# A change to a kernel

A Trainium2 kernel in raw Bass. Each change is traced through the code before it is run; then its result is given, and at the end why.

## The inputs

From the reference program:

~~~python
kernel_name = 'mk_decoder_postln_d2_seqx_r8_2ffb65'
~~~

The reference program's inputs, by name, type and shape:

~~~text
x: float32 [2, 256, 512]
ctx_4096: float32 [2, 512, 512]
mask_1x1xSxS2_ff0: float32 [1, 1, 256, 512]
L0_attn_wq: float32 [4096, 512]
L0_attn_wk: float32 [1024, 512]
L0_attn_wv: float32 [1024, 512]
L0_attn_wo: float32 [512, 4096]
L0_xattn_x1_scale: float32 [1]
L0_xattn_x1_zp: float32 [1]
L0_xattn_x2_scale: float32 [1]
L0_xattn_x2_zp: float32 [1]
L0_ffn_W_res: float32 [16, 512]
L0_ffn_W_pre: float32 [4, 512]
L0_ffn_W_post: float32 [4, 512]
L0_ffn_H_res_base: float32 [4, 4]
L0_ffn_H_pre_base: float32 [4]
L0_ffn_H_post_base: float32 [4]
L0_ffn_gate: float32 [1]
L0_ffn_W_branch: float32 [128, 128]
L1_attn_Wq: float32 [4096, 512]
L1_attn_Wk: float32 [1024, 512]
L1_attn_Wv: float32 [1024, 512]
L1_attn_Wo: float32 [512, 4096]
L1_attn_Wg: float32 [4096, 512]
L1_attn_Win: float32 [32, 512]
L1_attn_dt_bias: float32 [32]
L1_attn_A_log_bias: float32 [32]
L1_attn_gnorm_w: float32 [128]
L1_xattn_Wq: float32 [4096, 512]
L1_xattn_Wk: float32 [1024, 512]
L1_xattn_Wv: float32 [1024, 512]
L1_xattn_Wo: float32 [512, 4096]
L1_xattn_q_norm_w: float32 [128]
L1_xattn_k_norm_w: float32 [128]
L1_ffn_weight: float32 [512, 512]
L1_ffn_bias: float32 [512]
L1_ffn_lora_A: float32 [3, 16, 512]
L1_ffn_lora_B: float32 [3, 512, 16]
L1_ffn_lora_start_indices: int32 [4]
~~~

## The kernel

This version passes the check below. Parts that the changes do not touch are left out, as marked.

~~~python
from contextlib import ExitStack
import math
import concourse.bass as bass
from concourse import mybir
F32 = mybir.dt.float32
F32R = mybir.dt.float32r
BF16 = mybir.dt.bfloat16
I32 = mybir.dt.int32
ALU = mybir.AluOpType
ACT = mybir.ActivationFunctionType
AX = mybir.AxisListType
P = 128
B, L, D = 2, 256, 512
T = B * L
NT = T // P
KC = D // P
C = 512
CT = C // P
HD = 128
NG, GH = 8, 4
# ... lines 21 to 27 left out
STREAMS = 4
LORA, RANK = 3, 16
ROUND = 12582912.0
def decoder_kernel(nc, a, out):
    sems = {}
    with ExitStack() as ctx:
        address = {}
        def sb(name, shape, dt=F32):
            address[name] = -(-nc.sbuf_base // 32) * 32
            return ctx.enter_context(nc.sbuf_tensor(name, shape, dt))
        def over(name, shape, host, skip=0):
            return nc.alloc_sbuf_tensor_at(name, shape, F32R, offset=address[host] + skip)
        def sem(name):
            if name not in sems:
                sems[name] = ctx.enter_context(nc.semaphore(name))
            return sems[name]
        def due(value):
            return not isinstance(value, int) or value > 0
        x = sb("x", [P, NT, D])
        xT = sb("xT", [P, KC, T])
        wq = [sb(f"wq{i}", [P, KC, GH * HD]) for i in range(2)]
        wkv = [sb(f"wkv{i}", [P, KC, 2 * HD]) for i in range(2)]
        wo = [sb(f"wo{i}", [P, GH, D]) for i in range(2)]
        wg = [sb(f"wg{i}", [P, KC, GH * HD]) for i in range(2)]
        qT = [sb(f"qT{i}", [P, GH, T]) for i in range(2)]
        kT = [sb(f"kT{i}", [P, B * C]) for i in range(2)]
        v = [sb(f"v{i}", [P, B * CT, HD]) for i in range(2)]
        attT = [sb(f"attT{i}", [P, GH, T]) for i in range(2)]
# ... lines 56 to 60 left out
        identb = sb("identb", [P, P], BF16)
# ... lines 62 to 71 left out
        bank = [ctx.enter_context(nc.psum_tensor(f"bank{i}", [P, 512], F32)) for i in range(8)]
# ... lines 73 to 88 left out
        cols = sb("cols", [P, 10, NG * GH])
# ... lines 90 to 93 left out
        ones = sb("ones", [P, P])
        dvec = sb("dvec", [P, 4])
        yss = [sb(f"yss{i}", [P, 3, GH]) for i in range(2)]
        amask = sb("amask", [P, 2, C])
# ... lines 98 to 101 left out
        low = sb("low", [64, T])
# ... lines 103 to 107 left out
        def groups(engine, body, count=NG):
            for g in range(2):
                body(g, g)
            with engine.Fori(1, count // 2) as i:
                for p in range(2):
                    body(2 * i + p, p)
        def piped_groups(engine, body):
            for g in range(2):
                body(g, g, False)
            with engine.Fori(1, NG // 2 - 1) as i:
                for p in range(2):
                    body(2 * i + p, p, False)
            for g in range(NG - 2, NG):
                body(g, g % 2, g == NG - 1)
        def rope_psum_copies(eng, l, g, j, src):
# ... lines 123 to 127 left out
            eng.activation(tmp[2 + j % 2][64:128, :], src[0:64, :], ACT.Copy).then_inc(sem(f"{l}_unproj"), 1)
        def rope_sin_part(eng, l, g, j):
            eng.wait_ge(sem(f"{l}_unproj"), 5 * g + j + 1)
            if due(5 * g + j - 1):
                eng.wait_ge(sem(f"{l}_rope"), 5 * g + j - 1)
            eng.tensor_tensor(halves(tmp[4 + j % 2]), halves(tmp[2 + j % 2]), per_batch(sin),
                              ALU.mult).then_inc(sem(f"{l}_sinp"), 1)
# ... lines 135 to 144 left out
        def per_batch(t):
            return t[:, :].unsqueeze(1).broadcast_to([P, B, L])
        def product(eng, dst, lhs, rhs, start, stop):
            (a_high, a_low), (b_high, b_low) = lhs, rhs
# ... lines 149 to 154 stand in the diff
            if done:
                last.then_inc(sem(done), 1)
        def out_mm(eng, l, p, dst, t, heads, cnt=None):
            for h in heads:
                last = eng.matmul(dst[:, :], attT[p][:, h, t * P:(t + 1) * P], wo[p][:, h, :],
                                  start=(h == 0), stop=(h == GH - 1))
            if heads[-1] == GH - 1:
                last.then_inc(sem(f"{l}_out"), 1)
        def residual_add(eng, l, g, t, src):
            eng.wait_ge(sem(f"{l}_out"), 4 * g + t + 1)
# ... lines 165 to 167 left out
        OUT_BANKS = [3, 4, 1, 0]
        def load_group(sp, l, g, p, extra=(), before=()):
            for name, per in before:
                sp.wait_ge(sem(name), per * (NG - 1 + g))
            for name, dst, src, used, per in (("wkv", wkv, a[f"{l}_wkv"], "kvdone", 1),
                                              ("wq", wq, a[f"{l}_wq"], "proj", 5), *extra,
                                              ("wo", wo, a[f"{l}_wo"], "out", 4)):
                if due(per * (g - 1)):
# ... lines 176 to 190 stand in the diff
                    for c in range(KC):
                        last = pe.matmul(bank[2][:, t * P:(t + 1) * P], xT[:, c, t * P:(t + 1) * P],
# ... lines 193 to 205 stand in the diff
                    if due(8 * g + s - 1):
                        pe.wait_ge(sem("l0_scaled"), 8 * g + s - 1)
                    pe.wait_ge(sem("l0_rope"), 5 * g + 2 + h)
                    k0 = kT[p][:, b * L:b * L + P]
# ... lines 210 to 217 left out
                def turn_probs(s):
# ... lines 219 to 223 left out
                    for at in (0, P, 2 * P):
                        done = pe.transpose(dst[:, at:at + P], src[:, at:at + P], ident[:, :])
                    done.then_inc(sem("l0_turn"), 1)
                def values(s):
                    h, b = s // B, s % B
                    dst = bank[7 if s % 2 == 0 else 2]
# ... lines 230 to 236 stand in the diff
                    pe.matmul(dst[:, P:L], v[p][:, 2 * b + 1, :], pt[:, L:L + P], start=False, stop=True,
                              skip_group_check=True).then_inc(sem("l0_value"), 1)
                def pair(step, h):
                    step(B * h)
                    step(B * h + 1)
# ... lines 242 to 263 left out
                pair(values, 2)
# ... lines 265 to 282 stand in the diff
                query(0, 0, h)
            piped_groups(nc.tensor, body)
        def l0_scalar(act):
# ... lines 286 to 291 left out
            def body(g, p, last):
                def exps(s):
# ... lines 294 to 296 left out
                    for n, (at, to) in enumerate(((0, P), (P, 3 * P))):
                        done = act.activation(prob[s % 2][:, 0, at:to], logit[s % 2][:, 0, at:to], ACT.Exp,
                                              bias=rmax[s % 2][:, n:n + 1],
                                              accum_out=rsum[s % 2][:, n:n + 1])
                    done.then_inc(sem("l0_exp"), 1)
                def turned(s):
# ... lines 303 to 305 left out
                    act.activation(probT[s % 2][:, :, :].rearrange("p a b -> p (a b)")[:, 0:3 * P],
                                   bank[5 + s % 2][:, 0:3 * P], ACT.Copy).then_inc(sem("l0_turned"), 1)
# ... lines 308 to 314 stand in the diff
                    step(B * h + 1)
                n = None if last else g + 1
                pair(exps, 0)
                if not last:
                    rope_psum_copies(act, "l0", n, 0, bank[0])
                pair(turned, 0)
# ... lines 321 to 328 stand in the diff
                if not last:
                    rope_psum_copies(act, "l0", n, 1, bank[1])
                pair(headed, 1)
# ... lines 332 to 335 left out
                if not last:
                    rope_psum_copies(act, "l0", n, 3, bank[1])
                pair(headed, 2)
                if not last:
# ... lines 340 to 355 stand in the diff
                    dve.wait_ge(sem("l0_score"), 8 * g + s + 1)
# ... lines 357 to 361 left out
                    for n, (at, to) in enumerate(((0, P), (P, 3 * P))):
                        done = dve.tensor_reduce(rmax[s % 2][:, n:n + 1], logit[s % 2][:, 0, at:to], AX.X,
                                                 ALU.max, negate=True)
                    done.then_inc(sem("l0_max"), 1)
                def normalise(s):
# ... lines 367 to 369 left out
                    for n, (at, to) in enumerate(((0, P), (P, 3 * P))):
# ... lines 371 to 376 stand in the diff
                n = None if last else g + 1
                pair(maxima, 0)
                pair(normalise, 0)
                pair(maxima, 1)
                if not last:
                    if due(8 * (n - 1)):
# ... lines 383 to 398 stand in the diff
                if isinstance(g, int) and g == 1:
# ... lines 400 to 405 stand in the diff
            piped_groups(nc.vector, body)
        TURN_BANKS = [5, 6, 7, 2]
        def ln_vector(dve, n, after=None):
# ... lines 409 to 418 left out
            for t in range(NT):
                dve.tensor_scalar(x[:, t, :], x[:, t, :], mv[:, t, 0:1], lnr[:, 1, t:t + 1],
                                  ALU.subtract, ALU.mult).then_inc(sem("ln_x"), 1)
# ... lines 422 to 432 left out
        def ln_split(dve, n):
            for t in range(NT):
                dve.wait_ge(sem("ln_xT"), NT * n + t + 1)
                cols = slice(t * P, (t + 1) * P)
                dve.tensor_tensor(xT_low[:, :, cols],
                                  bank[TURN_BANKS[t]][:, :].rearrange("p (c t) -> p c t", c=KC),
                                  xT_high[:, :, cols].bitcast(F32), ALU.subtract).then_inc(sem("xT_low"), 1)
        def ln_scalar(act, n, high=None):
# ... lines 441 to 446 left out
        def fake_quant(eng, t, k, done, seen=0):
            s, z, r = quant[:, 2 * k:2 * k + 1], quant[:, 2 * k + 1:2 * k + 2], quant[:, 4 + k:5 + k]
            src, dst = t if isinstance(t, tuple) else (t, t)
            for n, (a0, a1, o0, o1) in enumerate(((r, z, ALU.mult, ALU.add), (0.0, 255.0, ALU.max, ALU.min),
                                                  (ROUND, ROUND, ALU.add, ALU.subtract),
                                                  (z, s, ALU.subtract, ALU.mult))):
                if n:
                    if due(seen + n):
                        eng.wait_ge(sem(done), seen + n)
                eng.tensor_scalar(dst, src if n == 0 else dst, a0, a1, o0, o1).then_inc(sem(done), 1)
        def cross_vector(dve):
            q1 = attT[0]
            for t in range(NT):
                dve.wait_ge(sem("ln_xT"), t + 1)
                cols = slice(t * P, (t + 1) * P)
# ... lines 462 to 466 left out
        def cross_tensor(pe):
            q1 = attT[0]
            pe.wait_ge(sem("quant_c"), B * CT)
# ... lines 470 to 508 left out
        def mix_vector(dve):
# ... lines 510 to 578 left out
            for t in range(NT):
# ... lines 580 to 582 left out
                at = [0] * STREAMS
                for j in range(STREAMS):
# ... lines 585 to 591 left out
                    for i in range(STREAMS):
                        acci = acc[:, i * P:(i + 1) * P]
                        h = hres[:, t, i * 4 + j:i * 4 + j + 1]
                        if due(at[i]):
                            dve.wait_ge(sem("mixed"), at[i])
# ... lines 597 to 604 left out
        def sink_rounds(eng, who, r0, n, h4=None, over_rows=None, over_cols=None):
            for k in range(n):
                for side in range(2):
                    half_step = 2 * (r0 + k) + side
                    factor = zsm[:, 4 + side, :]
                    if who == "pool":
# ... lines 611 to 616 left out
                        else:
                            eng.tensor_tensor(fac[:, side, :], factor, ones[:, 0:16], ALU.mult).then_inc(sem("gathered"), 1)
# ... lines 619 to 663 left out
        def decay(b, blk):
            flat = probT[b][:, :, :].rearrange("p a b -> p (a b)")
# ... lines 666 to 672 stand in the diff
            last.then_inc(sem("dt"), 1)
            pe.wait_ge(sem("dt_vector"), 4)
            for n in range(10):
                src, at = ((row(6), n * P), (row(5), (n - 4) * P), (row(7), (n - 8) * L))[(n >= 4) + (n >= 8)]
# ... lines 677 to 683 stand in the diff
            act.wait_ge(sem("dt_vector"), 2)
# ... lines 685 to 717 left out
        def l1_load_rows(sp, g, p):
            for b in range(B):
# ... lines 720 to 722 left out
                sp.dma_start(grow(b, p), src.unsqueeze(0).broadcast_to([P, GH, L])).then_inc(sem(f"l1_rows{b}{p}"), 16)
        def l1_tensor(pe):
            def body(g, p):
                turn = 8 * (g - p) + 16
# ... lines 727 to 747 left out
                def outputs(b):
                    pe.wait_ge(sem("l1_v"), g + 1)
                    for c in range(2):
                        n = 2 * b + c
                        pe.wait_ge(sem("l1_w"), 6 * g + 3 * b + (1 if c == 0 else 3))
                        if due(4 * g + n - 1):
                            pe.wait_ge(sem("l1_z"), 4 * g + n - 1)
                        for h in range(GH):
                            hs = slice(h * P, (h + 1) * P)
                            last = pe.matmul(bank[6 + c][:, hs], decay(b, c)[:, hs], v[p][:, 2 * b, :],
                                             start=True, stop=(c == 0))
                            if c:
                                last = pe.matmul(bank[6 + c][:, hs], decay(b, 2)[:, hs], v[p][:, 2 * b + 1, :],
                                                 start=False, stop=True)
                        last.then_inc(sem("l1_y"), 1)
# ... lines 763 to 814 left out
        def l1_scalar(act):
            def body(g, p):
# ... lines 817 to 824 left out
                def sigmoid(t):
# ... lines 826 to 829 left out
                    at = 3 * (4 * g + t)
# ... lines 831 to 873 left out
        def l1_gpsimd(pool):
            def body(g, p):
                for j in range(5):
                    rope_sin_part(pool, "l1", g, j)
                for t in range(NT):
                    pool.wait_ge(sem("l1_sig"), 3 * (4 * g + t + 1))
                    pool.tensor_tensor(q2[:, 4 * p + t, :], q2[:, 4 * p + t, :], sig[t % 2][:, :],
                                       ALU.mult).then_inc(sem("l1_sil"), 1)
                for n in range(NT):
                    pool.wait_ge(sem("l1_ymean"), 4 * g + n + 1)
                    if due(4 * g + n - 1):
                        pool.wait_ge(sem("l1_z"), 4 * g + n - 1)
                    pool.tensor_tensor(yss[n % 2][:, 2, :], yss[n % 2][:, 1, :], half[:, :], ALU.pow)\
                        .then_inc(sem("l1_yrms"), 1)
            groups(nc.gpsimd, body)
        def l1_vector(dve):
            def body(g, p):
# ... lines 891 to 932 left out
                dve.tensor_copy(gc[p][:, :, :], cols[:, :, bass.ds(GH * g, GH)]).then_inc(sem("l1_gc"), 1)
# ... lines 934 to 982 left out
        def kv_tensor(pe):
            def body(g, p):
                pe.wait_ge(sem(f"kv_w{p}"), 8 * (g - p) + 16)
                weights = kT[p][:, :].rearrange("p (c n) -> p c n", c=KC)
                for n in range(4):
                    if due(4 * g + n - 1):
                        pe.wait_ge(sem("kv_copied"), 4 * g + n - 1)
                    for i in range(2):
                        t = 2 * n + i
                        for c in range(KC):
                            last = pe.matmul(bank[KV_BANKS[n % 2]][:, i * 256:(i + 1) * 256],
                                             wg[t // CT][:, c, t % CT * P:(t % CT + 1) * P], weights[:, c, :],
                                             start=(c == 0), stop=(c == KC - 1))
                    last.then_inc(sem("kv_proj"), 1)
            for b in range(B):
                pe.wait_ge(sem(f"ld_ctxT{b}"), 16)
            groups(nc.tensor, body)
        def kv_copy(act, unit):
# ... lines 1001 to 1006 left out
            for dst, at in ((logit, 0), (prob, HD)):
                last = act.activation(flat(dst[p])[:, n * 256:(n + 1) * 256].rearrange("p (t c) -> p t c", t=2),
                                      src[:, :, at:at + HD], ACT.Copy)
# ... lines 1010 to 1021 stand in the diff
            def source(name):
                return a[name][bass.ds(g, 1)]
            if first:
                sp.wait_ge(sem("l1_rope"), 5 * NG)
                sp.wait_ge(sem("l1_out"), 4 * (NG - 1 + g))
# ... lines 1027 to 1032 left out
            if due(4 * (g - 1)):
                sp.wait_ge(sem("x_proj"), 4 * (g - 1))
# ... lines 1035 to 1039 left out
            if due(4 * (g - 1)):
                sp.wait_ge(sem("x_out"), 4 * (g - 1))
# ... lines 1042 to 1054 stand in the diff
                    if due(4 * (n - 2) + 3 + h):
                        pe.wait_ge(sem("x_added"), 4 * (n - 2) + 3 + h)
# ... lines 1057 to 1067 stand in the diff
                    last = pe.matmul(bank[(h + 1) % 2][:, t:t + 1], tmp[2 + h % 2][:, t * P:(t + 1) * P],
                                     ones[:, 0:1], start=True, stop=True)
# ... lines 1070 to 1078 left out
            def body(g, p, last_group):
                n, turn = g + 1, 8 * (g - p) + 16
# ... lines 1081 to 1096 left out
                def turn_probs(s):
                    pe.wait_ge(sem("x_norm"), 8 * g + s + 1)
                    for half_ in range(2):
                        if due(16 * g + 2 * (s - 1) + half_ + 1):
                            pe.wait_ge(sem("x_turned"), 16 * g + 2 * (s - 1) + half_ + 1)
                        for kt in range(2):
                            for c in range(2):
                                last = pe.transpose(bank[5 + half_][:, kt * L + c * P:kt * L + (c + 1) * P],
                                                    prob[s % 2][:, c, (2 * half_ + kt) * P:(2 * half_ + kt + 1) * P],
                                                    ident[:, :])
# ... lines 1107 to 1114 stand in the diff
                        last = pe.matmul(bank[VALUE_BANKS[s % 2]][:, 0:L], v[p][:, b * CT + kt, :],
                                         probT[s % 2][:, kt, :], start=(kt == 0), stop=(kt == CT - 1))
# ... lines 1117 to 1125 left out
                pe.wait_ge(sem(f"x_values{p}"), turn)
# ... lines 1127 to 1134 left out
                ahead(query, 3)
                turn_probs(7)
# ... lines 1137 to 1165 stand in the diff
            turn_keys(0, 0)
            piped_groups(nc.tensor, body)
        VALUE_BANKS = [2, 7]
        def x_scalar(act):
# ... lines 1170 to 1177 left out
            def query(n, p, h):
                act.wait_ge(sem("x_proj"), 4 * n + h + 1)
# ... lines 1180 to 1185 left out
                act.activation(qT[p][:, h, :], bank[(h + 1) % 2][:, :], ACT.Copy).then_inc(sem("x_q"), 1)
            def keys_out(n, p):
                for half_ in range(2):
                    act.wait_ge(sem("x_kturn"), 2 * n + half_ + 1)
                    act.activation(kT[p][:, half_ * C:(half_ + 1) * C], bank[5 + half_][:, :], ACT.Copy,
                                   scale=dvec[:, 3:4]).then_inc(sem("x_k"), 1)
            def body(g, p, last_group):
# ... lines 1193 to 1204 left out
                def turned(s):
                    if due(8 * g + s - 1):
                        act.wait_ge(sem("x_value"), 8 * g + s - 1)
                    for half_ in range(2):
                        act.wait_ge(sem("x_turn"), 16 * g + 2 * s + half_ + 1)
                        act.activation(probT[s % 2][:, 2 * half_:2 * half_ + 2, :].rearrange("p a b -> p (a b)"),
                                       bank[5 + half_][:, :], ACT.Copy).then_inc(sem("x_turned"), 1)
                def headed(s):
                    h, b = s // B, s % B
                    if s == 0:
                        if due(4 * g):
                            act.wait_ge(sem("x_out"), 4 * g)
                    act.wait_ge(sem("x_value"), 8 * g + s + 1)
                    act.activation(att_high[:, h, b * L:(b + 1) * L], bank[VALUE_BANKS[s % 2]][:, 0:L],
                                   ACT.Copy).then_inc(sem("x_headed"), 1)
# ... lines 1220 to 1238 left out
            squares(0, 0)
            for h in range(GH):
# ... lines 1241 to 1255 stand in the diff
            split(pool, wq_high[0], wq_low[0], wq[0], x_wq_ready(0))
        def x_gpsimd(pool):
# ... lines 1258 to 1266 left out
            def body(g, p, last_group):
                if not last_group:
                    key_pow(g + 1)
                pool.wait_ge(sem(f"x_wo{p}"), 8 * (g - p) + 16)
                if due(4 * g):
                    pool.wait_ge(sem("x_out"), 4 * g)
                split(pool, wo_high, wo_low[p], wo[p], x_wo_ready(g, last_group))
                if not last_group:
                    query_pow(g + 1, 1 - p, 0)
                    query_pow(g + 1, 1 - p, 1)
                if not isinstance(g, int) or g < NG - 2:
                    if due(8 * (g - p) + 32):
                        pool.wait_ge(sem(f"x_wq{p}"), 8 * (g - p) + 32)
                    split(pool, wq_high[p], wq_low[p], wq[p], x_wq_ready(g + 2))
                if not last_group:
                    query_pow(g + 1, 1 - p, 2)
                    query_pow(g + 1, 1 - p, 3)
# ... lines 1284 to 1287 left out
            pool.wait_ge(sem("l1_gate"), 4 * NG)
# ... lines 1289 to 1292 left out
        def x_vector(dve):
# ... lines 1294 to 1307 left out
            def body(g, p, last_group):
# ... lines 1309 to 1333 left out
                def low(s):
                    h, b = s // B, s % B
# ... lines 1336 to 1342 stand in the diff
                ahead(key_mean)
# ... lines 1344 to 1356 left out
                low(5)
                ahead(query_mean, 3)
                low(6)
# ... lines 1360 to 1366 stand in the diff
            for h in range(GH):
# ... lines 1368 to 1371 left out
        def ffn_tensor(pe):
# ... lines 1373 to 1377 left out
            for t in range(NT):
# ... lines 1379 to 1381 left out
                pe.wait_ge(sem("low"), 2)
# ... lines 1383 to 1392 left out
        def ffn_vector(dve):
            dve.wait_ge(sem("lora"), 1)
            dve.wait_ge(sem("low_ones"), 1)
            for b in range(B):
                dve.tensor_scalar(low[0:NR, b * L:(b + 1) * L], bank[7][0:NR, b * L:(b + 1) * L],
                                  sel[:, b:b + 1], None, ALU.mult).then_inc(sem("low"), 1)
# ... lines 1399 to 1404 left out
        def _(sp):
# ... lines 1406 to 1412 stand in the diff
            for dst, name in ((quant[:, 0:4], "quant"), (base[:, :], "base"), (gate[:, 0:1], "gate")):
                sp.dma_start(dst, a[name].broadcast_to([P, dst.shape[1]])).then_inc(sem("ld_small"), 16)
# ... lines 1415 to 1429 stand in the diff
                load_group(sp, "l1", g, g, (), (("l0_kvdone", 1), ("l0_proj", 5), ("l0_out", 4)))
            kv_sync(sp)
            gate_load = (("wg", wg, a["l1_wg"], "gate", 4),)
            for g in range(2):
                sp.wait_ge(sem("kv_proj"), 4 * NG)
                sp.dma_start(wg[g][:, :, :], a["l1_wg"][g]).then_inc(sem(f"l1_wg{g}"), 16)
            for g in range(2):
                sp.wait_ge(sem(f"kv_out{g}"), 32 * NG // 2)
# ... lines 1438 to 1448 left out
            sp.dma_start(amask[:, :, :], a["amask"]).then_inc(sem("ld_mask"), 16)
# ... lines 1450 to 1452 left out
            sp.wait_ge(sem("x_proj"), 4 * (NG - 1))
            sp.dma_start(wq[0][:, :, :], a["ffn_w"]).then_inc(sem("ld_ffn"), 16)
            for dst, name in ((loraA[:, :, :], "loraA"), (loraB[:, :], "loraB"), (lim[:, :], "lim")):
                sp.dma_start(dst, a[name]).then_inc(sem("ld_ffn"), 16)
            sp.dma_start(starts[:, :], a["starts"].broadcast_to([LORA * RANK, 4])).then_inc(sem("ld_ffn"), 16)
# ... lines 1458 to 1462 left out
        def _(act):
# ... lines 1464 to 1471 left out
            ln_scalar(act, 3, xT_high)
            x_scalar(act)
            ln_scalar(act, 4)
# ... lines 1475 to 1486 stand in the diff
            x_gpsimd_first(pool)
            ln_gpsimd(pool, 3)
            pool.memset(low[:, :], 1.0).then_inc(sem("low_ones"), 1)
            x_gpsimd(pool)
            ln_gpsimd(pool, 4)
            ln_gpsimd(pool, 5)
# ... lines 1493 to 1499 stand in the diff
            ln_tensor(pe, 1)
            mix_tensor(pe)
            kv_tensor(pe)
            pe.wait_ge(sem("kv_copied"), 4 * NG)
            ln_tensor(pe, 2)
# ... lines 1505 to 1517 stand in the diff
            dve.tensor_scalar(gate[:, 1:2], gate[:, 0:1], -1.0, 80.0, ALU.mult, ALU.min).then_inc(sem("quant"), 1)
            l0_vector(dve)
            ln_vector(dve, 0, ("l0_added", 4 * (NG - 1) + 1))
            cross_vector(dve)
# ... lines 1522 to 1528 stand in the diff
            ln_split(dve, 3)
# ... lines 1530 to 1610 left out
~~~

## The check

Each version is built for the chip and then run in the instruction-level simulator with its race detector on. The run must end, and the outputs must be finite and agree with the reference within bounds. A version can fail by a data race, a semaphore race, a deadlock, NaN or inf, wrong values, a read of memory that it has not written, or a refusal by the build. The simulator fills memory that was never written with NaN and refuses most reads of bytes that still belong to an earlier tile.

## Change 1, to the kernel above

~~~diff
--- before.py
+++ after.py
@@ -149,6 +149,27 @@
             eng.matmul(dst, a_high, b_high, start=start, stop=False)
             eng.matmul(dst, a_low, b_high, start=False, stop=False)
             return eng.matmul(dst, a_high, b_low, start=False, stop=stop)
+        def split(pool, high, low, t, ready):
+            one = ones[:, 0:1].broadcast_to([P, t.shape[2]])
+            for c in range(t.shape[1]):
+                last = pool.tensor_tensor(high[:, c, :], t[:, c, :], one, ALU.mult)
+            last.then_inc(sem("split"), 1)
+            pool.wait_ge(sem("split"), ready - 1)
+            for c in range(t.shape[1]):
+                last = pool.tensor_tensor(low[:, c, :], t[:, c, :], high[:, c, :].bitcast(F32), ALU.subtract)
+            last.then_inc(sem("split"), 1)
+        def project_split(eng, dst, w, cols, rhs, done):
+            for c in range(KC):
+                last = product(eng, dst, (w[0][:, c, cols], w[1][:, c, cols]), (rhs[0][c][:, :], rhs[1][c][:, :]),
+                               c == 0, c == KC - 1)
+            last.then_inc(sem(done), 1)
+        def out_split(eng, l, dst, t, heads, w):
+            cols = slice(t * P, (t + 1) * P)
+            for h in heads:
+                last = product(eng, dst[:, :], (att_high[:, h, cols], att_low[:, h, cols]),
+                               (w[0][:, h, :], w[1][:, h, :]), h == 0, h == GH - 1)
+            if heads[-1] == GH - 1:
+                last.then_inc(sem(f"{l}_out"), 1)
         def project(eng, dst, w, cols, rhs, done=None):
             for c in range(KC):
                 last = eng.matmul(dst, w[:, c, cols], rhs[:, c, :], start=(c == 0), stop=(c == KC - 1))
@@ -176,15 +197,32 @@
                     sp.wait_ge(sem(f"{l}_{used}"), per * (g - 1))
                 sp.dma_start(dst[p][:, :, :], src[bass.ds(g, 1)].rearrange("a p c n -> (a p) c n"))\
                   .then_inc(sem(f"{l}_{name}{p}"), 16)
+        att_high = over("att_high", [P, GH, T], "attT0")
+        att_low = over("att_low", [P, GH, T], "attT1")
+        wq_high = [over(f"wq_high{i}", [P, KC, GH * HD], f"wg{i}") for i in range(2)]
+        wq_low = [over(f"wq_low{i}", [P, KC, GH * HD], f"wq{i}") for i in range(2)]
+        wo_low = [over(f"wo_low{i}", [P, GH, D], f"wo{i}") for i in range(2)]
+        l0_wo_high = over("l0_wo_high", [P, GH, D], "wg1")
+        l0_wk = [over(f"l0_wk{i}", [P, KC, HD], f"kT{i}", T * 4) for i in range(2)]
+        l0_xT = ([over(f"l0_xT_high{c}", [P, T], host, at) for c, (host, at) in
+                  enumerate((("sig0", 0), ("sig1", 0), ("amask", 0), ("amask", C * 4)))],
+                 [over(f"l0_xT_low{c}", [P, T], host, C * 4)
+                  for c, host in enumerate(("logit0", "logit1", "prob0", "prob1"))])
+        def l0_wk_ready(n):
+            return 2 if isinstance(n, int) and n == 0 else 6 * n - 2
+        def l0_wo_ready(g, last):
+            return 46 if last else 6 * g + 8
+        L0_SPLIT = 46
         def l0_tensor(pe):
             def loads(n, p):
                 return 8 * (n - p) + 16
             def key(n, p):
-                pe.wait_ge(sem(f"l0_wkv{p}"), loads(n, p))
+                pe.wait_ge(sem("split"), l0_wk_ready(n))
                 if due(5 * n):
                     pe.wait_ge(sem("l0_unproj"), 5 * n)
-                project(pe, bank[0][:, :], wkv[p], slice(0, HD), xT, "l0_proj")
+                project_split(pe, bank[0][:, :], l0_wk, slice(0, HD), l0_xT, "l0_proj")
             def value(n, p):
+                pe.wait_ge(sem(f"l0_wkv{p}"), loads(n, p))
                 if due(8 * (n - 1)):
                     pe.wait_ge(sem("l0_headed"), 8 * (n - 1))
                 for t in range(NT):
@@ -193,13 +231,15 @@
                                          wkv[p][:, c, HD:2 * HD], start=(c == 0), stop=(c == KC - 1))
                 last.then_inc(sem("l0_kvdone"), 1)
             def query(n, p, h):
-                if h == 0:
-                    pe.wait_ge(sem(f"l0_wq{p}"), loads(n, p))
+                if isinstance(n, int) and n == 0:
+                    pe.wait_ge(sem("xT_low"), 2 * KC)
+                else:
+                    pe.wait_ge(sem("split"), 6 * n)
                 if due(5 * n + h):
                     pe.wait_ge(sem("l0_unproj"), 5 * n + h)
-                project(pe, bank[(h + 1) % 2][:, :], wq[p], slice(h * HD, (h + 1) * HD), xT, "l0_proj")
+                project_split(pe, bank[(h + 1) % 2][:, :], (wq_high[0], wq_low[p]),
+                              slice(h * HD, (h + 1) * HD), l0_xT, "l0_proj")
             def body(g, p, last):
-                turn = 8 * (g - p) + 16
                 def scores(s):
                     h, b = s // B, s % B
                     dst = bank[3 + s % 2]
@@ -230,7 +270,7 @@
                     pe.wait_ge(sem("l0_turned"), 8 * g + s + 1)
                     pe.wait_ge(sem("l0_v"), g + 1 if last else g + 2)
                     if due(8 * g + s - 1):
-                        pe.wait_ge(sem("l0_headed"), 8 * g + s - 1)
+                        pe.wait_ge(sem("att_low"), 8 * g + s - 1)
                     pt = probT[s % 2][:, :, :].rearrange("p a b -> p (a b)")
                     pe.matmul(dst[:, 0:L], v[p][:, 2 * b, :], pt[:, 0:L], start=True, stop=False,
                               skip_group_check=True)
@@ -265,18 +305,20 @@
                 if not last:
                     query(n, 1 - p, 3)
                 pair(turn_probs, 3)
-                pe.wait_ge(sem(f"l0_wo{p}"), turn)
+                w = (l0_wo_high, wo_low[p])
+                pe.wait_ge(sem("split"), l0_wo_ready(g, last))
                 pe.wait_ge(sem("l0_scaled"), 8 * g + 8)
-                pe.wait_ge(sem("l0_headed"), 8 * g + 6)
-                out_mm(pe, "l0", p, bank[3], 0, [0, 1, 2])
+                pe.wait_ge(sem("att_low"), 8 * g + 6)
+                out_split(pe, "l0", bank[3], 0, [0, 1, 2], w)
                 pair(values, 3)
-                out_mm(pe, "l0", p, bank[4], 1, [0, 1, 2])
-                pe.wait_ge(sem("l0_headed"), 8 * g + 8)
-                out_mm(pe, "l0", p, bank[3], 0, [3])
-                out_mm(pe, "l0", p, bank[4], 1, [3])
+                out_split(pe, "l0", bank[4], 1, [0, 1, 2], w)
+                pe.wait_ge(sem("att_low"), 8 * g + 8)
+                out_split(pe, "l0", bank[3], 0, [3], w)
+                out_split(pe, "l0", bank[4], 1, [3], w)
                 pe.wait_ge(sem("l0_unproj"), 5 * (g + 2) if not last else 5 * NG)
-                out_mm(pe, "l0", p, bank[1], 2, [0, 1, 2, 3])
-                out_mm(pe, "l0", p, bank[0], 3, [0, 1, 2, 3])
+                out_split(pe, "l0", bank[1], 2, [0, 1, 2, 3], w)
+                out_split(pe, "l0", bank[0], 3, [0, 1, 2, 3], w)
+            pe.wait_ge(sem("xT_low"), KC)
             key(0, 0)
             value(0, 0)
             for h in range(GH):
@@ -308,7 +350,7 @@
                 def headed(s):
                     h, b = s // B, s % B
                     act.wait_ge(sem("l0_value"), 8 * g + s + 1)
-                    act.activation(attT[p][:, h, b * L:(b + 1) * L], bank[7 if s % 2 == 0 else 2][:, 0:L],
+                    act.activation(att_high[:, h, b * L:(b + 1) * L], bank[7 if s % 2 == 0 else 2][:, 0:L],
                                    ACT.Copy).then_inc(sem("l0_headed"), 1)
                 def pair(step, h):
                     step(B * h)
@@ -321,8 +363,8 @@
                 pair(exps, 1)
                 if not last:
                     value(n, 1 - p)
-                if due(4 * (g - 1)):
-                    act.wait_ge(sem("l0_out"), 4 * (g - 1))
+                if due(4 * g):
+                    act.wait_ge(sem("l0_out"), 4 * g)
                 pair(headed, 0)
                 pair(turned, 1)
                 pair(exps, 2)
@@ -340,16 +382,50 @@
                     rope_psum_copies(act, "l0", n, 4, bank[0])
                 pair(turned, 3)
                 pair(headed, 3)
+            act.wait_ge(sem("ld_xT"), 16)
+            for c in range(KC):
+                act.activation(l0_xT[0][c][:, :], xT[:, c, :], ACT.Copy).then_inc(sem("first_high"), 1)
+            act.wait_ge(sem("l0_wq0"), 16)
+            for c in range(KC):
+                act.activation(wq_high[0][:, c, :], wq[0][:, c, :], ACT.Copy).then_inc(sem("first_high"), 1)
             rope_psum_copies(act, "l0", 0, 0, bank[0])
             value(0, 0)
             for h in range(GH):
                 rope_psum_copies(act, "l0", 0, h + 1, bank[(h + 1) % 2])
             piped_groups(nc.scalar, body)
         def l0_gpsimd(pool):
-            def body(g, p):
-                for j in range(5):
-                    rope_sin_part(pool, "l0", g, j)
-            groups(nc.gpsimd, body)
+            def split_keys(n, p, ready):
+                if due(8 * (n - p) + 16):
+                    pool.wait_ge(sem(f"l0_wkv{p}"), 8 * (n - p) + 16)
+                if due(5 * (n - 1) + 1):
+                    pool.wait_ge(sem("l0_proj"), 5 * (n - 1) + 1)
+                split(pool, l0_wk[0], l0_wk[1], wkv[p][:, :, 0:HD], ready)
+            def body(g, p, last):
+                n = g + 1
+                if not last:
+                    if due(8 * (n - (1 - p)) + 16):
+                        pool.wait_ge(sem(f"l0_wq{1 - p}"), 8 * (n - (1 - p)) + 16)
+                    if due(5 * n):
+                        pool.wait_ge(sem("l0_proj"), 5 * n)
+                    split(pool, wq_high[0], wq_low[1 - p], wq[1 - p], 6 * n)
+                    rope_sin_part(pool, "l0", n, 0)
+                pool.wait_ge(sem(f"l0_wo{p}"), 8 * (g - p) + 16)
+                if due(4 * g):
+                    pool.wait_ge(sem("l0_out"), 4 * g)
+                split(pool, l0_wo_high, wo_low[p], wo[p], l0_wo_ready(g, last))
+                if not last:
+                    rope_sin_part(pool, "l0", n, 1)
+                if not isinstance(g, int) or g < NG - 2:
+                    split_keys(g + 2, p, l0_wk_ready(g + 2))
+                if not last:
+                    for j in range(2, 5):
+                        rope_sin_part(pool, "l0", n, j)
+            split_keys(0, 0, l0_wk_ready(0))
+            rope_sin_part(pool, "l0", 0, 0)
+            split_keys(1, 1, l0_wk_ready(1))
+            for j in range(1, 5):
+                rope_sin_part(pool, "l0", 0, j)
+            piped_groups(nc.gpsimd, body)
         def l0_vector(dve):
             def body(g, p, last):
                 def maxima(s):
@@ -371,6 +447,12 @@
                         done = dve.tensor_scalar(prob[s % 2][:, 0, at:to], prob[s % 2][:, 0, at:to],
                                                  rsum[s % 2][:, 2 + n:3 + n], None, ALU.mult)
                     done.then_inc(sem("l0_norm"), 1)
+                def rest(s):
+                    h, b = s // B, s % B
+                    dve.wait_ge(sem("l0_headed"), 8 * g + s + 1)
+                    at = (slice(None), h, slice(b * L, (b + 1) * L))
+                    dve.tensor_tensor(att_low[at], bank[7 if s % 2 == 0 else 2][:, 0:L],
+                                      att_high[at].bitcast(F32), ALU.subtract).then_inc(sem("att_low"), 1)
                 def pair(step, h):
                     step(B * h)
                     step(B * h + 1)
@@ -383,16 +465,21 @@
                         dve.wait_ge(sem("l0_score"), 8 * (n - 1))
                     rope_sum(dve, "l0", n, 0, kT[1 - p][:, 0:T])
                 pair(normalise, 1)
+                pair(rest, 0)
                 pair(maxima, 2)
+                pair(rest, 1)
                 pair(normalise, 2)
                 if not last:
                     rope_sum(dve, "l0", n, 1, qT[1 - p][:, 0, :])
                 pair(maxima, 3)
                 if not last:
                     rope_sum(dve, "l0", n, 2, qT[1 - p][:, 1, :])
+                pair(rest, 2)
                 pair(normalise, 3)
                 if not last:
                     rope_sum(dve, "l0", n, 3, qT[1 - p][:, 2, :])
+                pair(rest, 3)
+                if not last:
                     rope_sum(dve, "l0", n, 4, qT[1 - p][:, 3, :])
                 for t in range(NT):
                     residual_add(dve, "l0", g, t, bank[OUT_BANKS[t]])
@@ -400,6 +487,14 @@
                     dve.wait_ge(sem("ld_ctx"), 16)
                     for t in range(0, B * CT, 4):
                         fake_quant(dve, q2[:, t:t + 4, :], 1, "quant_c", t)
+            for c in range(KC):
+                dve.wait_ge(sem("first_high"), c + 1)
+                dve.tensor_tensor(l0_xT[1][c][:, :], xT[:, c, :], l0_xT[0][c][:, :].bitcast(F32), ALU.subtract)\
+                   .then_inc(sem("xT_low"), 1)
+            for c in range(KC):
+                dve.wait_ge(sem("first_high"), KC + c + 1)
+                dve.tensor_tensor(wq_low[0][:, c, :], wq[0][:, c, :], wq_high[0][:, c, :].bitcast(F32),
+                                  ALU.subtract).then_inc(sem("xT_low"), 1)
             rope_sum(dve, "l0", 0, 0, kT[0][:, 0:T])
             for h in range(GH):
                 rope_sum(dve, "l0", 0, h + 1, qT[0][:, h, :])
@@ -666,7 +761,7 @@
             return flat[:, blk * 512:(blk + 1) * 512] if blk < 2 else tmp[6 + b][:, :]
         L1_OUT = [1, 0, 3, 4]
         def dt_tensor(pe):
-            pe.wait_ge(sem("ld_l1"), 16 * 5)
+            pe.wait_ge(sem("ld_l1"), 16 * 4)
             pe.wait_ge(sem("ln_xT"), NT * 3)
             for c in range(KC):
                 last = pe.matmul(bank[0][0:NG * GH, :], win[:, c, :], xT[:, c, :], start=(c == 0), stop=(c == KC - 1))
@@ -677,7 +772,7 @@
                 last = pe.transpose(bank[1][:, n * 32:(n + 1) * 32], src[:, at:at + P], ident[0:32, 0:32])
             last.then_inc(sem("dt_turn"), 1)
         def dt_scalar(act):
-            act.wait_ge(sem("ld_l1"), 16 * 5)
+            act.wait_ge(sem("ld_l1"), 16 * 4)
             act.activation(hvec[:, 2:3], hvec[:, 1:2], ACT.Exp).then_inc(sem("dt_scalar"), 1)
             act.wait_ge(sem("dt_vector"), 1)
             act.activation(row(1), row(1), ACT.Exp).then_inc(sem("dt_scalar"), 1)
@@ -1010,12 +1105,10 @@
             last.then_inc(sem("kv_copied"), 1)
         xT_high = over("xT_high", [P, KC, T], "q2")
         xT_low = over("xT_low", [P, KC, T], "xT")
-        wq_high = [over(f"wq_high{i}", [P, KC, GH * HD], f"wg{i}") for i in range(2)]
-        wq_low = [over(f"wq_low{i}", [P, KC, GH * HD], f"wq{i}") for i in range(2)]
+        x_xT = [[t[:, c, :] for c in range(KC)] for t in (xT_high, xT_low)]
+        X_SPLIT = L0_SPLIT
+        X_LOW = 8 * NG
         wo_high = over("wo_high", [P, GH, D], "q2", KC * T * 4)
-        wo_low = [over(f"wo_low{i}", [P, GH, D], f"wo{i}") for i in range(2)]
-        att_high = over("att_high", [P, GH, T], "attT0")
-        att_low = over("att_low", [P, GH, T], "attT1")
         def raw_keys(p, half_):
             return tmp[4 * p + half_]
         def x_load(sp, g, p, first=False):
@@ -1042,13 +1135,13 @@
             sp.dma_start(wo[p][:, :, :], source("x_wo").rearrange("a p c n -> (a p) c n"))\
               .then_inc(sem(f"x_wo{p}"), 16)
         def x_wo_ready(g, last_group=False):
-            return 4 * g + (4 if last_group else 6)
+            return X_SPLIT + 4 * g + (4 if last_group else 6)
         def x_wq_ready(n):
-            return 2 if isinstance(n, int) and n == 0 else 4 * n
+            return X_SPLIT + (2 if isinstance(n, int) and n == 0 else 4 * n)
         def x_tensor(pe):
             def query(n, p, h):
                 if h == 0:
-                    pe.wait_ge(sem("x_split"), x_wq_ready(n))
+                    pe.wait_ge(sem("split"), x_wq_ready(n))
                 if h < 2:
                     if due(4 * (n - 1) + 3 + h):
                         pe.wait_ge(sem("x_qmean"), 4 * (n - 1) + 3 + h)
@@ -1057,11 +1150,8 @@
                 else:
                     if due(4 * n + h - 1):
                         pe.wait_ge(sem("x_qmean"), 4 * n + h - 1)
-                cols = slice(h * HD, (h + 1) * HD)
-                for c in range(KC):
-                    last = product(pe, bank[(h + 1) % 2][:, :], (wq_high[p][:, c, cols], wq_low[p][:, c, cols]),
-                                   (xT_high[:, c, :], xT_low[:, c, :]), c == 0, c == KC - 1)
-                last.then_inc(sem("x_proj"), 1)
+                project_split(pe, bank[(h + 1) % 2][:, :], (wq_high[p], wq_low[p]),
+                              slice(h * HD, (h + 1) * HD), x_xT, "x_proj")
             def query_sums(n, p, h):
                 pe.wait_ge(sem("x_q"), 4 * n + h + 1)
                 for t in range(NT):
@@ -1107,8 +1197,8 @@
                         last.then_inc(sem("x_turn"), 1)
                 def values(s):
                     b = s % B
-                    if due(8 * g + s - 1):
-                        pe.wait_ge(sem("x_low"), 8 * g + s - 1)
+                    if due(X_LOW + 8 * g + s - 1):
+                        pe.wait_ge(sem("att_low"), X_LOW + 8 * g + s - 1)
                     for kt in range(CT):
                         if kt % 2 == 0:
                             pe.wait_ge(sem("x_turned"), 16 * g + 2 * s + kt // 2 + 1)
@@ -1137,29 +1227,23 @@
                 values(6)
                 ahead(query_sums, 3)
                 ahead(turn_keys)
-                def outputs(dst, t, heads):
-                    for h in heads:
-                        cols = slice(t * P, (t + 1) * P)
-                        last = product(pe, dst[:, :], (att_high[:, h, cols], att_low[:, h, cols]),
-                                       (wo_high[:, h, :], wo_low[p][:, h, :]), h == 0, h == GH - 1)
-                    if heads[-1] == GH - 1:
-                        last.then_inc(sem("x_out"), 1)
-                pe.wait_ge(sem("x_split"), x_wo_ready(g, last_group))
+                w = (wo_high, wo_low[p])
+                pe.wait_ge(sem("split"), x_wo_ready(g, last_group))
                 pe.wait_ge(sem("x_scaled"), 16 * g + 16)
-                pe.wait_ge(sem("x_low"), 8 * g + 6)
-                outputs(bank[3], 0, [0, 1, 2])
+                pe.wait_ge(sem("att_low"), X_LOW + 8 * g + 6)
+                out_split(pe, "x", bank[3], 0, [0, 1, 2], w)
                 values(7)
-                outputs(bank[4], 1, [0, 1, 2])
-                pe.wait_ge(sem("x_low"), 8 * g + 8)
-                outputs(bank[3], 0, [3])
-                outputs(bank[4], 1, [3])
+                out_split(pe, "x", bank[4], 1, [0, 1, 2], w)
+                pe.wait_ge(sem("att_low"), X_LOW + 8 * g + 8)
+                out_split(pe, "x", bank[3], 0, [3], w)
+                out_split(pe, "x", bank[4], 1, [3], w)
                 if last_group:
                     if due(4 * g):
                         pe.wait_ge(sem("x_added"), 4 * g)
                 for t in (2, 3):
                     if not last_group:
                         pe.wait_ge(sem("x_qmean"), 4 * n + t + 1)
-                    outputs(bank[OUT_BANKS[t]], t, [0, 1, 2, 3])
+                    out_split(pe, "x", bank[OUT_BANKS[t]], t, [0, 1, 2, 3], w)
             for h in range(GH):
                 query(0, 0, h)
                 query_sums(0, 0, h)
@@ -1241,15 +1325,6 @@
                 query(0, 0, h)
             keys_out(0, 0)
             piped_groups(nc.scalar, body)
-        def split(pool, high, low, t, ready):
-            one = ones[:, 0:1].broadcast_to([P, t.shape[2]])
-            for c in range(t.shape[1]):
-                last = pool.tensor_tensor(high[:, c, :], t[:, c, :], one, ALU.mult)
-            last.then_inc(sem("x_split"), 1)
-            pool.wait_ge(sem("x_split"), ready - 1)
-            for c in range(t.shape[1]):
-                last = pool.tensor_tensor(low[:, c, :], t[:, c, :], high[:, c, :].bitcast(F32), ALU.subtract)
-            last.then_inc(sem("x_split"), 1)
         def x_gpsimd_first(pool):
             pool.wait_ge(sem("l1_gate"), 4 * (NG - 1))
             pool.wait_ge(sem("x_wq0"), 16)
@@ -1336,7 +1411,7 @@
                     dve.wait_ge(sem("x_headed"), 8 * g + s + 1)
                     at = (slice(None), h, slice(b * L, (b + 1) * L))
                     dve.tensor_tensor(att_low[at], bank[VALUE_BANKS[s % 2]][:, 0:L], att_high[at].bitcast(F32),
-                                      ALU.subtract).then_inc(sem("x_low"), 1)
+                                      ALU.subtract).then_inc(sem("att_low"), 1)
                 logits(0)
                 logits(1)
                 normalise(0)
@@ -1360,7 +1435,7 @@
                 low(7)
                 for t in range(NT):
                     residual_add(dve, "x", g, t, bank[OUT_BANKS[t]])
-            dve.wait_ge(sem("ld_l1"), 16 * 5)
+            dve.wait_ge(sem("ld_l1"), 16 * 4)
             dve.tensor_tensor(dvec[:, 3:4], dvec[:, 1:2], dvec[:, 2:3], ALU.mult)
             key_mean(0, 0)
             norm_keys(0, 0)
@@ -1406,7 +1481,7 @@
             sp.dma_start(xT[:, :, :], a["xT"]).then_inc(sem("ld_xT"), 16)
             load_group(sp, "l0", 0, 0)
             for dst, name in ((ident, "ident"), (cos, "cos"), (sin, "sin"), (keys, "keys"), (causal, "causal"),
-                              (identb, "identb")):
+                              (identb, "identb"), (ones, "ones")):
                 sp.dma_start(dst[:, :], a[name]).then_inc(sem("ld_const"), 16)
             sp.dma_start(x[:, :, :], a["x"]).then_inc(sem("ld_x"), 16)
             load_group(sp, "l0", 1, 1)
@@ -1415,15 +1490,16 @@
             for dst, name in ((wmix[:, :, :], "wmix"), (branch[:, :], "branch"), (eye4[:, :], "eye4")):
                 sp.dma_start(dst, a[name]).then_inc(sem("ld_small"), 16)
             sp.dma_start(q2[:, :, :], a["ctx"]).then_inc(sem("ld_ctx"), 16)
-            for b in range(B):
-                sp.dma_start(wg[b][:, :, :], a["ctxT"][b]).then_inc(sem(f"ld_ctxT{b}"), 16)
             with nc.sync.Fori(1, NG // 2) as i:
                 for p in range(2):
                     load_group(sp, "l0", 2 * i + p, p)
             for dst, name in ((win[:, :, :], "win"), (hvec[:, 0:2], "hvec"), (lower[:, :], "lower"),
-                              (ones[:, :], "ones"), (dvec[:, 0:3], "dvec")):
+                              (dvec[:, 0:3], "dvec")):
                 sp.dma_start(dst, a[name]).then_inc(sem("ld_l1"), 16)
             sp.wait_ge(sem("l0_score"), 8 * NG)
+            sp.wait_ge(sem("l0_out"), 4 * NG)
+            for b in range(B):
+                sp.dma_start(wg[b][:, :, :], a["ctxT"][b]).then_inc(sem(f"ld_ctxT{b}"), 16)
             for g in range(2):
                 kv_weights_load(sp, g, g)
             for g in range(2):
@@ -1475,12 +1551,11 @@
         @block.gpsimd
         def _(pool):
             pool.memset(half[:, :], -0.5).then_inc(sem("half"), 1)
-            pool.wait_ge(sem("ld_const"), 6 * 16)
+            pool.wait_ge(sem("ld_const"), 7 * 16)
             l0_gpsimd(pool)
             ln_gpsimd(pool, 0)
             ln_gpsimd(pool, 1)
             mix_gpsimd(pool)
-            pool.wait_ge(sem("ld_l1"), 16 * 5)
             sink_gpsimd(pool)
             ln_gpsimd(pool, 2)
             l1_gpsimd(pool)
@@ -1493,7 +1568,7 @@
         @block.tensor
         def _(pe):
             pe.wait_ge(sem("ld_xT"), 16)
-            pe.wait_ge(sem("ld_const"), 6 * 16)
+            pe.wait_ge(sem("ld_const"), 7 * 16)
             l0_tensor(pe)
             ln_tensor(pe, 0)
             cross_tensor(pe)
@@ -1505,13 +1580,13 @@
             dt_tensor(pe)
             l1_tensor(pe)
             ln_tensor(pe, 3)
-            pe.wait_ge(sem("xT_low"), NT)
+            pe.wait_ge(sem("xT_low"), 2 * KC + NT)
             x_tensor(pe)
             ln_tensor(pe, 4)
             ffn_tensor(pe)
         @block.vector
         def _(dve):
-            dve.wait_ge(sem("ld_const"), 6 * 16)
+            dve.wait_ge(sem("ld_const"), 7 * 16)
             dve.wait_ge(sem("ld_x"), 16)
             dve.wait_ge(sem("ld_small"), 6 * 16)
             dve.reciprocal(quant[:, 4:6], quant[:, 0:4:2])
@@ -1522,7 +1597,7 @@
             ln_vector(dve, 1, ("cross_added", 1))
             mix_vector(dve)
             ln_vector(dve, 2, ("mixed", NT * 24 - (NT - 1)))
-            dve.wait_ge(sem("ld_l1"), 16 * 5)
+            dve.wait_ge(sem("ld_l1"), 16 * 4)
             dt_vector(dve)
             l1_vector(dve)
             ln_vector(dve, 3, ("l1_added", 4 * (NG - 1) + 1))
~~~

### Trace

1. Hunks in order.
- `split`, `project_split` and `out_split` are hoisted. `split` now counts on semaphore `split`.
- The overlays move up: `att_high`/`att_low` on attT0/1, `wq_high`/`wq_low`, `wo_low`. New are `l0_wo_high` (wg1), `l0_wk` (kT0/1 at byte 2048) and `l0_xT` (sig, amask, logit, prob).
- `l0_tensor`: key, query and out use three-product matmuls. Waits move to `split`, `xT_low` and `att_low`.
- `l0_scalar`: `headed` writes `att_high`, the out wait becomes `4*g`, and first copies count on `first_high`.
- `l0_gpsimd` is rewritten as a piped body with splits.
- `l0_vector` gains `rest` and the first low parts.
- `ones` moves from `ld_l1` (5 to 4) to `ld_const` (6 to 7). The ctxT loads move behind `l0_out`. The pool's `ld_l1` wait goes.
- x phase: offsets `X_SPLIT` = 46 and `X_LOW` = 64; the `xT_low` wait becomes 2*KC+NT = 12.

2. Count of `split`, with two increments per call.
- Prologue: keys 0 give 2, keys 1 give 4.
- Body 0: wq(1) 6, wo(0) 8, keys(2) 10; the formulas give 6, 8, 6*2-2 = 10.
- Body 3: wq(4) 24, wo(3) 26, keys(5) 28.
- Body 5: 36, 38, keys(7) 40. Body 6 has no keys: 42, 44. Body 7: wo only, 46, which is `46 if last`.
- Each inner wait on `ready - 1` is therefore exactly the high half. x starts at 48, then wq(1) 50, wo(0) 52 and so on to 46+32. The counts agree.

3. Overlay extents.
- xT chunk: T*4 = 2048 bytes. amask is [P,2,C] = 4096 bytes, so both chunks fit.
- logit and prob have a second row at C*4 = 2048; the printed l0 code uses only `[:, 0, ...]`.
- sig is multiplied against a 512-wide `q2` row, so 2048 bytes.
- kT is 4096 bytes; l0 keys use `0:T` and `l0_wk` takes the upper 2048. Both `rope_sum(... kT[1 - p][:, 0:T])` and `kT[p][:, b * L:b * L + P]` stay below it.
- amask is DMA'd much later, after the l1 gate loads. Whether a hidden early load aliases these hosts is in left-out lines.

4. Who writes `l0_xT` before the first read? ACT waits `ld_xT` and copies with `first_high`. DVE waits `c + 1`, subtracts, and counts `xT_low`. PE waits `xT_low` KC = 4 before `key(0, 0)`. query(0) waits 8, after DVE has replaced `wq[0]` by its low part in place. ACT's read of wq[0] comes before DVE's write through `KC + c + 1`. Closed.

5. Single-buffered `l0_wk`. The split for n waits `l0_proj` 5(n-1)+1, which is key(n-1): n=1 needs 1, n=2 needs 6, n=7 needs 31. Projection order is key then four queries, so 6 is key(1). `wkv` reloads need kvdone g-1; value(g-2) is expected behind key(g-2) in the PE queue, and that key waited for its split. The middle order is partly hidden; the prologue shows key before value.

6. Single `wq_high[0]`: the split for n waits `l0_proj` 5n, all queries of n-1. The reload of `wq[p]` waits 5(g-1), so query(g-2, 3), a reader of `wq_low[p]`, is done. `l0_wo_high`: the split waits `l0_out` 4g, the outs of g-1. `wo_low[p]` is reloaded after 4(g-1). All hold for g = 0, 3 and 7.

7. `att_high` has one copy now. `headed(0)` waits `l0_out` 4g, so the outs of group g-1 have finished reading. `rest` writes `att_low` only after `l0_headed`, hence behind the same wait. PE reads heads 0 to 2 after `att_low` 8g+6 and head 3 after 8g+8.

8. PSUM banks 7 and 2 gain a second reader. `values(s)` waits `att_low` 8g+s-1, which is rest(s-2), the same bank. Suspicion: `value(n)` writes bank 2 waiting only on `l0_headed` 8(n-1), while rest(7) of the previous group reads bank 2. For n=2, body 1: PE passed `pe.wait_ge(sem("att_low"), 8 * g + 8)` at g=0 earlier in its own stream, so rest(7) is complete. ACT's reads of one bank come before DVE's through `l0_headed`.

9. Does the added DVE work make a cycle? DVE: rest(pair 0) needs ACT headed 0, which needs values 0. ACT reaches it after exps 1 and `value(n)`, which need only maxima 1 and PE; both are earlier on DVE. rest(1) needs headed(1), which follows rope copy 1 and exps 2; maxima(2) comes before rest(1). ACT's rope copy 3 can need rope_sum 1, which follows rest(1), and headed(1) is earlier than that copy. rest(2) needs headed(2), which sits behind rope copy 3; a release by rope_sum 1 is earlier on DVE. rest(3) needs headed(3), behind rope copy 4, itself released by rope_sum 2 at most. rope_sum 4 now follows rest(3), and ACT's printed steps up to headed(3) include no need for it. The exact rope copy waits are left out.

10. Pool in the same body: wq split (needs `l0_proj` 5(g+1), finished before body g), sine 0, wo split (outs of g-1), sine 1, keys(g+2) (key(g+1) and its load), sines 2 to 4. For the load, SP must have passed wo(g+1), which needs outs 4g; those are done. The PE outs wait on `l0_unproj` 5(g+2), fed by ACT, and do not feed back into this body of the pool. No cycle is seen.

11. tmp reuse at a group border: `rope_sin_part(n,0)` waits only `l0_rope` 5n-1, while rope_sum(n-1,4) reads tmp[4]. It also waits `l0_unproj` 5n+1, made by ACT after exps(0) of the body, which need maxima(0). DVE issues that after rope_sum 4 of the body before. The maxima's read waits and engine completion lines are partly hidden, but moving rope_sum 4 behind rest(3) keeps it in front.

12. ctxT into wg0/wg1: SP waits `l0_out` 32, so `wq_high[0]` and `l0_wo_high` have been read for the last time. `kv_tensor` waits `ld_ctxT{b}`. `kv_weights_load` into kT also comes after, so `l0_wk` is free.

13. Constants: `ld_l1` has win, hvec, lower, dvec = 4 DMAs, and all printed waits say 64. `ld_const` has 7 and the printed waits in pool, PE and DVE say 112. The removed pool wait guarded `ones`, now covered by the pool's 112. An ACT wait could sit in left-out lines and is not guessed at.

14. `att_low`: l0 makes 64; x waits 64+8g+s-1. `xT_low`: 8 from l0 plus NT gives 12. Both agree.

15. Operands: `rest` has one PSUM input and one SBUF input on VectorE, 4-byte data, legal. The pool splits touch only SBUF. The PE operands are float32r on both sides, produced by ACT, DVE or pool writes under those names. `t.shape[2]` is HD for the key slice, matching `l0_wk`.

16. Numerically the high and low parts nearly restore the products that the plain projection made (`product` leaves out low times low), so the values should stay within bounds.

17. Weighing: no printed line yields a fault. The riskiest new access is DVE's `rest(7)` on bank 2 against the next `value(n)`, closed by PE's earlier wait on `att_low` 8g+8. Remaining risk lies in hidden aliases and the hidden rope waits. The forecast is a pass.

Verdict before the run: it passes the check (chance of passing: 80 in 100).

### Result

The version passed the check.

## Why change 1 passed

A near version read memory that it had not written, or went out of bounds:

~~~text
RuntimeError: Attempt to read data for sbuf tensor l0_xT_low0_64 (id: 106) accessed memory that's uninitialized
~~~

From that version to this one:

~~~diff
--- before.py
+++ after.py
@@ -319,4 +319,5 @@
                 out_split(pe, "l0", bank[1], 2, [0, 1, 2, 3], w)
                 out_split(pe, "l0", bank[0], 3, [0, 1, 2, 3], w)
+            pe.wait_ge(sem("xT_low"), KC)
             key(0, 0)
             value(0, 0)
~~~

The easiest place to break is the first projection. `key(0, 0)` now reads `l0_xT` through `project_split`, and its own waits cover only the weights: `pe.wait_ge(sem("split"), l0_wk_ready(n))` with value 2 counts Pool splits of `wkv[0]`. The low parts of xT come from another engine: DVE waits `first_high` at `c + 1`, subtracts and increments `xT_low`, once per chunk. `pe.wait_ge(sem("xT_low"), KC)` before `key(0, 0)` therefore waits for all 4 low chunks, and through `first_high` for the 4 high chunks that ACT copied.

The near version lacks exactly that line. Its next wait on `xT_low`, 2 * KC = 8 in `query(0, 0, 0)`, stands behind the key in PE's stream. The message names `l0_xT_low0_64`, the low chunk 0 that the key's products read; the reading instruction is not named, so likely the first key projection. PE's early `ld_xT` wait covers the loaded `xT`, not the two derived copies.

The deciding rule comes from the code and the message: a read of another engine's result needs a wait that covers the producer's write, directly or through other engines, or the memory may still be uninitialized. The Trainium skill's overview agrees that engines run in parallel and synchronize only through semaphores. Chip behaviour of the near version: not run.

The trace in hindsight. The forecast was right. Step 4 decided it: it asked who writes `l0_xT` before the first read and closed that with PE's wait for `xT_low` at KC = 4 before `key(0, 0)`, then 8 before the first query. The near run confirms that this wait is needed. Step 17 ranked bank 2 as the riskiest access, while the tested line was the one of step 4.

The pass settles, for the simulator only, the doubts about hidden host aliases in step 3, the hidden rope waits in step 9, the partly hidden maxima's read waits in step 11 and a possible hidden ACT wait in step 13. Step 5 rested partly on left-out lines for the middle order of key and value.

To carry over. When a projection is changed to read derived high and low copies instead of the loaded tensor, check that the very first reader has a wait that covers the making of all the copies, directly or through another engine's wait (as `xT_low` covers ACT's copies through `first_high`); the load's semaphore, the weight-split count and a later query's wait do not cover it.
